# A change to a kernel

A Trainium2 kernel in raw Bass. Each change is traced through the code before it is run; then its result is given, and at the end why.

## The inputs

The reference program's inputs, by name, type and shape:

~~~text
x: float32 [2, 2048, 512]
ctx_2048: float32 [2, 128, 1024]
mask_S_fk1: float32 [2048]
mask_S_fk0: float32 [2048]
L0_xattn_Wq: float32 [512, 1024]
L0_xattn_Wk: float32 [1024, 1024]
L0_xattn_Wv: float32 [1024, 1024]
L0_xattn_Wo: float32 [1024, 512]
L0_xattn_bo: float32 [512]
L0_xattn_token_indices_A: int32 [2]
L0_xattn_token_indices_B: int32 [2]
L1_xattn_Wq: float32 [512, 1024]
L1_xattn_Wk: float32 [1024, 1024]
L1_xattn_Wv: float32 [1024, 1024]
L1_xattn_Wo: float32 [1024, 512]
L1_xattn_bo: float32 [512]
L1_xattn_token_indices_A: int32 [2]
L1_xattn_token_indices_B: int32 [2]
~~~

## The kernel

This version passes the check below. Parts that the changes do not touch are left out, as marked.

~~~python
from contextlib import ExitStack
import concourse.bass as bass
from concourse import mybir
F32 = mybir.dt.float32
F32R = mybir.dt.float32r
I32 = mybir.dt.int32
ALU = mybir.AluOpType
ACT = mybir.ActivationFunctionType
AX_X = mybir.AxisListType.X
P = 128
LAYERS = 2
SUPPRESS = 20.0
def two_cross_attentions(nc, xT, ctxT, masks, Wk, Wv, Wq, Wo, bo, idx, yT):
    C, ROWS = xT.shape
    CT, BT = ctxT.shape
    HW = masks.shape[1]
    INNER = Wk.shape[2]
    B = ROWS // HW
    T = BT // B
    NI = idx.shape[1] // (2 * LAYERS)
    D = 64
    H = INNER // D
    PAIRS = H // 2
    Q = 512
    NCH = ROWS // Q
    CPB = HW // Q
    TOTAL = LAYERS * NCH
    XT = C // P
    KTL = CT // P
    NB = Q // P
    SCALE = float(D) ** -0.5
    SUP = 64
    MRW = 96
# ... lines 34 to 41 stand in the diff
    with ExitStack() as ctx:
        def sb(name, shape, dt):
            return ctx.enter_context(nc.sbuf_tensor(name, shape, dt))
        def sem(name):
            return ctx.enter_context(nc.semaphore(name))
        wq_hi = sb("wq_hi", [P, PAIRS, XT, P], F32R)
        wq_lo = sb("wq_lo", [P, PAIRS, XT, P], F32R)
        wo_hi = sb("wo_hi", [P, 2, XT, 4, P], F32R)
        wo_lo = sb("wo_lo", [P, 2, XT, 4, P], F32R)
        km = sb("km", [P, H, T], F32R)
        kt = sb("kt", [P, H, T], F32R)
        v = sb("v", [P, INNER], F32)
        x_f = sb("x_f", [P, XT, Q], F32)
        x_hi = sb("x_hi", [P, XT, Q], F32R)
        x_lo = sb("x_lo", [P, XT, Q], F32R)
# ... lines 57 to 62 left out
        res = sb("res", [P, XT, Q], F32)
        w_st = sb("w_st", [P, 2, 4, P], F32)
        rec = sb("rec", [P, Q], F32)
        rec_hi = sb("rec_hi", [P, Q], F32R)
        rec_lo = sb("rec_lo", [P, Q], F32R)
        sup_c = sb("sup_c", [P, Q], F32R)
        mneg = sb("mneg", [P, 2, NB, 32], F32)
        ident = sb("ident", [P, P], F32)
        rsel = sb("rsel", [P, 4, P], F32R)
# ... lines 72 to 79 stand in the diff
        s_lo = [o_lo[:, 2 * i:2 * i + 2, :].rearrange("p a b -> p (a b)") for i in range(4)]
        k_hi = qt[:, :, :, :].rearrange("p a b n -> p (a b n)")
        k_lo = qe[:, :, :, :].rearrange("p a b n -> p (a b n)")
        v_s = probs[:, 0:2, :, :].rearrange("p b n c -> p b (n c)")
        tok = rec
        ind = probs[:, 2, :, :].rearrange("p a n -> p (a n)")
        ind_a, ind_b, ind_n = (ind[:, i * T:(i + 1) * T] for i in range(3))
        idx_f = ind[:, 3 * T:3 * T + 2 * LAYERS * NI]
        idx_w = ind[:, 3 * T + 32:3 * T + 32 + 2 * LAYERS * NI]
        row_s = ind[:, 3 * T + 64:3 * T + 128]
        ints = probs[:, 3, 0, :].bitcast(I32)
        ext = sup_c[:, :].rearrange("p (l a t) -> p l a t", l=LAYERS, a=2)
        MR = 2 * HW // P
        m_f, m_hi, m_lo = w_st[0:MR, 0, 0, :], rec_hi[0:MR, 0:P], rec_lo[0:MR, 0:P]
        banks = [ctx.enter_context(nc.psum_tensor(f"bank{i}", [P, 512], F32)) for i in range(8)]
        q_ps, bc_ps, out_ps = banks[0], banks[2], banks[3]
# ... lines 96 to 103 stand in the diff
        w_used = sem("w_used")
        k_hi_done = sem("k_hi_done")
        k_lo_done = sem("k_lo_done")
        k_out = sem("k_out")
        v_done = sem("v_done")
        v_out = sem("v_out")
        consts = sem("consts")
        pool_c = sem("pool_c")
        small_in = sem("small_in")
        sup_out = sem("sup_out")
        ext_out = sem("ext_out")
        x_in = sem("x_in")
        x_hi_done = sem("x_hi_done")
        x_lo_done = sem("x_lo_done")
        sup_in = sem("sup_in")
        km_in = [sem(f"km_in{i}") for i in range(2)]
        kt_in = [sem(f"kt_in{i}") for i in range(2)]
        v_in = [sem(f"v_in{i}") for i in range(2)]
        q_done = sem("q_done")
# ... lines 123 to 142 left out
        out_done = sem("out_done")
        res_done = sem("res_done")
        r_in = [sem(f"r_in{i}") for i in range(XT)]
        y_out = [sem(f"y_out{i}") for i in range(XT)]
        sl_in = [[sem(f"{w}_sl_in{i}") for i in range(2)] for w in ("wq", "wo")]
        sl_hi = [sem("wq_sl_hi"), sem("wo_sl_hi")]
        sl_lo = [sem("wq_sl_lo"), sem("wo_sl_lo")]
# ... lines 150 to 159 stand in the diff
                eng.wait_ge(s, count)
        def pair(g, s, off):
            i = s + off
            dg, i = i // PAIRS, i % PAIRS
            c = g + dg
            if isinstance(c, int) and not 0 <= c < TOTAL:
                return None
            return c * PAIRS + i, c, i
        def chunks(eng, step):
            for s in (6, 7):
                step(-1, s, 0)
            for layer in range(LAYERS):
                g0 = layer * NCH
                alone = range(2) if layer == 0 else range(g0, g0 + 1)
                for g in alone:
                    for s in range(PAIRS):
                        step(g, s, layer)
                with eng.Fori(alone[-1] + 1, g0 + NCH - 1) as g:
                    for s in range(PAIRS):
                        step(g, s, layer)
                for s in range(PAIRS):
                    step(g0 + NCH - 1, s, layer)
            for s in range(PAIRS):
                step(TOTAL, s, LAYERS - 1)
        def layer_of(g, layer):
# ... lines 185 to 228 stand in the diff
                need(sp, x_lo_done, XT * c)
                src = xT if layer == 0 else x1_d
                if layer:
                    for t in range(XT):
                        sp.wait_ge(y_out[t], 16 * (c - NCH + 1))
                col = (c - layer * NCH) * Q
                sp.dma_start(x_f[:, :, :], src[:, bass.ds(col, Q)].rearrange("(t p) n -> p t n", p=P)).then_inc(x_in, 16)
            def load_sup(c):
# ... lines 237 to 254 stand in the diff
                cs = slice(half * 512, (half + 1) * 512)
                sp.dma_start(v[:, cs], v_d[lb, :, cs]).then_inc(v_in[half], 16)
            def load_res(c, t, layer):
# ... lines 258 to 276 stand in the diff
                here = inside or 0 <= g < TOTAL
                before = inside or g >= 1
                if here and nxt:
                    if s == 0:
                        load_x(g + 1, layer_of(g + 1, layer))
# ... lines 282 to 310 stand in the diff
                    dst = yT if lc == LAYERS - 1 else x1_d
                    sp.wait_ge(res_done, PAIRS * c + s + 1)
                    sp.dma_start(dst[t * P:(t + 1) * P, bass.ds((c - lc * NCH + 1) * Q - Q, Q)], res[:, t, :]).then_inc(y_out[t], 16)
            chunks(sp, step)
            for t in range(XT):
# ... lines 316 to 326 stand in the diff
                            pe.wait_ge(k_lo_done, 4 * l)
                        for m in range(PAIRS):
                            for i, (wt, cx) in enumerate(parts):
                                mm = pe.matmul(banks[m // 2][:, (m % 2) * BT:(m % 2 + 1) * BT],
                                               wt[:, m * P:(m + 1) * P], cx[:, kk, :],
                                               start=(kk == 0 and i == 0 and m % 2 == 0),
                                               stop=(kk == KTL - 1 and i == 2), skip_group_check=True)
                    else:
                        if w == KTL and l:
                            pe.wait_ge(v_done, 4 * l)
                        for b in range(B):
                            for nh in range(2):
                                for i, (wt, cx) in enumerate(parts):
                                    mm = pe.matmul(banks[4 + 2 * b + nh][:, :], cx[:, kk, b * T:(b + 1) * T],
                                                   wt[:, nh * 512:(nh + 1) * 512],
# ... lines 342 to 354 stand in the diff
                    pe.wait_ge(mrow_done, 2 * k + h + 1)
                    need(pe, p_done, 2 * k + h - 1)
                    hd = 2 * i + h
                    pe.matmul(lg_ps[h][:, :], km[:, hd, :], qe[:, i % 2, h, :], start=True, stop=False)
                    pe.matmul(lg_ps[h][:, :], kt[:, hd, :], qt[:, i % 2, h, :], start=False, stop=True)\
                      .then_inc(lg_done, 1)
            def spread(k, c, i):
                if i % 4 == 0:
                    pe.wait_ge(rec_done, 2 * c + i // 4 + 1)
                need(pe, on_done, k)
                pe.matmul(bc_ps[:, :], rsel[:, i % 4, :], rec_hi[:, :], start=True, stop=False)
# ... lines 366 to 375 stand in the diff
                for n in range(NB):
                    mm = pe.matmul(mx_ps[h][:, n * T:(n + 1) * T], qe[:, i % 2, h, n * P:(n + 1) * P],
                                   km[:, 2 * i + h, :], start=True, stop=True)
# ... lines 379 to 384 left out
            def probs_v(k, c, i):
# ... lines 386 to 388 left out
                need(pe, oun_done, k)
                for h in range(2):
                    hd = 2 * i + h
                    mm = pe.matmul(pv_ps[h * D:(h + 1) * D, :], v[:, hd * D:(hd + 1) * D], probs[:, i % 4, h, :],
                                   start=True, stop=True)
                mm.then_inc(pv_done, 1)
            def denominators(k, c, i):
                rnd = (i // 2) % 2
                if rnd == 0:
                    need(pe, rec_raw, 2 * c + i // 4)
# ... lines 399 to 402 left out
            def project_q(k, c, i):
                if i == 0:
                    pe.wait_ge(x_hi_done, XT * (c + 1))
                if isinstance(c, int) and c == NCH:
                    pe.wait_ge(sl_lo[0], i + 1)
                need(pe, qhi_done, 2 * k)
                need(pe, qlo_done, 2 * k)
                n = 0
                for wt, xx in ((wq_hi, x_hi), (wq_lo, x_hi), (wq_hi, x_lo)):
                    if i == 0 and xx is x_lo:
                        pe.wait_ge(x_lo_done, XT * (c + 1))
                    for t in range(XT):
                        mm = pe.matmul(q_ps[:, :], wt[:, i, t, :], xx[:, t, :], start=(n == 0), stop=(n == 3 * XT - 1))
                        n += 1
# ... lines 417 to 424 stand in the diff
                        pe.wait_ge(o_done, PAIRS * c + 4 * hf + kk + 1)
                    for n, (wt, oo) in enumerate(((wo_hi, o_hi), (wo_lo, o_hi), (wo_hi, o_lo))):
                        mm = pe.matmul(out_ps[:, :], wt[:, hf, t, kk, :], oo[:, 4 * hf + kk, :],
                                       start=(kk == 0 and n == 0), stop=(kk == 3 and n == 2))
                mm.then_inc(out_done, 1)
            def step(g, s, layer):
                now, ahead, far = pair(g, s, 0), pair(g, s, 1), pair(g, s, AHEAD)
                last, norm, unit = pair(g, s, -1), pair(g, s, -NORM), pair(g, s, -PAIRS)
# ... lines 433 to 444 left out
                if unit:
                    project_out(*unit, layer_of(unit[1], layer))
                if ahead:
                    turn_maxima(*ahead)
                if far:
                    project_q(*far)
# ... lines 451 to 500 stand in the diff
                    nc.scalar.activation(probs[:, i % 4, h, :], lg_ps[h][:, :], ACT.Exp).then_inc(p_done, 1)
            def q_dup(k, c, i):
                act.wait_ge(qhi_done, 2 * k + 2)
                nc.scalar.copy(qt[0:D, i % 2, :, :], qe[0:D, i % 2, :, :]).then_inc(qdup_done, 1)
            def copy_o(k, c, i):
                act.wait_ge(pv_done, k + 1)
                need(act, o_done, k - 3)
                nc.scalar.copy(o_f[:, i % 4, :], pv_ps[:, :]).then_inc(oun_done, 1)
            def max_rows(k, c, i):
# ... lines 510 to 525 stand in the diff
                    q_hi(*ahead)
                if now:
                    exps(*now)
                if ahead:
                    q_dup(*ahead)
                if s == 6 and (not isinstance(g, int) or 0 <= g < TOTAL - 1):
                    split_x(g + 1)
                if ahead:
                    max_rows(*ahead)
                if last:
# ... lines 536 to 544 stand in the diff
            chain = [0]
            def link(ins):
# ... lines 547 to 569 stand in the diff
                    link(nc.vector.scalar_tensor_tensor(out=dst, in0=row_s[:, 0:1], scalar=float(hi), in1=dst,
                                                        op0=ALU.is_lt, op1=ALU.mult))
                for n, lo in enumerate((SUP, SUP + 2)):
                    is_row(row_s[:, 1 + n:2 + n], lo, lo + 2)
                for h in range(2):
                    is_row(row_s[:, 3 + h:4 + h], MRW + h, MRW + h + 1)
                for n in range(4):
                    for h in range(2):
                        r = 32 * (2 * (n % 2) + h) + n // 2
                        c0 = 5 + 2 * n + h
# ... lines 580 to 626 stand in the diff
                for h in range(2):
                    dve.wait_ge(qhi_done, 2 * k + h + 1)
                    need(dve, lg_done, 2 * k + h - 3)
                    nc.vector.tensor_tensor(qt[D:P, i % 2, h, :], q_ps[h * D:(h + 1) * D, :], qe[0:D, i % 2, h, :],
                                            ALU.subtract).then_inc(qlo_done, 1)
            def row_max(k, c, i, h):
                dve.wait_ge(mx_done, 2 * k + h + 1)
                if h == 0:
                    need(dve, mt_done, k - 1)
                nc.vector.tensor_reduce(mneg[:, i % 2, :, h], mx_ps[h][:, :].rearrange("p (n t) -> p n t", t=T), AX_X,
                                        ALU.max, negate=True).then_inc(mred_done, 1)
            def normalise(k, c, i):
                dve.wait_ge(bc_done, k + 1)
                dve.wait_ge(oun_done, k + 1)
                nc.vector.tensor_tensor(o_f[:, i % 4, :], o_f[:, i % 4, :], bc_ps[:, :], ALU.mult).then_inc(on_done, 1)
            def split_o(k, c, i):
                need(dve, out_done, PAIRS * c + 4 * (i // 4) - 4)
# ... lines 644 to 646 left out
                nc.vector.tensor_tensor(o_lo[:, i, :], o_f[:, i % 4, :], o_hi[:, i, :], ALU.subtract).then_inc(o_done, 1)
            def reciprocals(k, c, i):
# ... lines 649 to 651 left out
                need(dve, bc_done, 4 * n)
# ... lines 653 to 655 left out
                nc.vector.tensor_tensor(rec_lo[:, :], rec[:, :], rec_hi[:, :], ALU.subtract).then_inc(rec_done, 1)
            def add_out(k, c, i, lc):
                hf, t = i // 4, i % 4
                dve.wait_ge(out_done, k + 1)
                if hf == 0:
                    dve.wait_ge(r_in[t], 16 * (c + 1))
                    ins = nc.vector.scalar_tensor_tensor(out=res[:, t, :], in0=out_ps[:, :], scalar=bo_s[:, lc, t:t + 1],
                                                         in1=res[:, t, :], op0=ALU.add, op1=ALU.add)
                else:
# ... lines 665 to 678 stand in the diff
                    q_lo(*ahead)
                    row_max(*ahead, 0)
                if norm and s % 4 == 0:
# ... lines 682 to 685 left out
                if s == 6 and (not isinstance(g, int) or 0 <= g < TOTAL - 1):
                    split_x(g + 1)
# ... lines 688 to 690 left out
                if last and last[2] % 4 == 3:
                    reciprocals(*last)
                if unit:
# ... lines 694 to 702 stand in the diff
            nc.gpsimd.iota(ints[:, 64:64 + T], pattern=[[1, T]], base=0, channel_multiplier=0).then_inc(pool_c, 1)
            nc.gpsimd.iota(ints[:, 32:33], pattern=[[0, 1]], base=0, channel_multiplier=1).then_inc(pool_c, 1)
            nc.gpsimd.memset(mneg[:, :, :, :], 0.0).then_inc(pool_c, 1)
            for r in range(2):
                nc.gpsimd.memset(ssel[:, r, 0:1], 1.0 - r).then_inc(pool_c, 1)
                nc.gpsimd.memset(ssel[:, r, 1:2], float(r)).then_inc(pool_c, 1)
# ... lines 709 to 719 stand in the diff
            pool.wait_ge(k_out, 16 * K_STORES * LAYERS)
            def rows(k, c, i):
                need(pool, lg_done, 2 * k - 2)
                if i == 0:
                    pool.wait_ge(sup_in, 16 * (c + 1))
                for h in range(2):
                    src = sup_c[SUP:P, :].bitcast(F32)
                    nc.gpsimd.tensor_tensor(qe[SUP:P, i % 2, h, :], src, src, ALU.add).then_inc(mz_done, 1)
            def step(g, s, layer):
                far = pair(g, s, AHEAD)
                if far:
                    rows(*far)
            chunks(pool, step)
def kernel(**inputs):
# ... lines 734 to 739 left out
    arrays = {
        "xT": np.ascontiguousarray(a["x"].reshape(Bn * HWn, Cn).T),
        "ctxT": np.ascontiguousarray(a["ctx_2048"].reshape(-1, a["ctx_2048"].shape[-1]).T),
        "masks": np.stack([a["mask_S_fk1"], a["mask_S_fk0"]]),
        "Wk": np.stack([a[l + "Wk"] for l in lay]),
        "Wv": np.stack([a[l + "Wv"] for l in lay]),
        "Wq": np.stack([a[l + "Wq"] for l in lay]),
        "Wo": np.stack([a[l + "Wo"] for l in lay]),
        "bo": np.ascontiguousarray(np.stack([a[l + "bo"] for l in lay]).reshape(-1, P).T),
        "idx": np.concatenate([a[l + "token_indices_" + s] for l in lay for s in "AB"])[None, :],
    }
    nc = bacc.Bacc("TRN2", target_bir_lowering=False, num_devices=1)
    args = [nc.dram_tensor(n, x.shape, mybir.dt.from_np(x.dtype), kind="ExternalInput").ap() for n, x in arrays.items()]
    yT = nc.dram_tensor("yT", (Cn, Bn * HWn), F32, kind="ExternalOutput").ap()
# ... lines 754 to 756 left out
~~~

## The check

Each version is built for the chip and then run in the instruction-level simulator with its race detector on. The run must end, and the outputs must be finite and agree with the reference within bounds. A version can fail by a data race, a semaphore race, a deadlock, NaN or inf, wrong values, a read of memory that it has not written, or a refusal by the build. The simulator fills memory that was never written with NaN and refuses most reads of bytes that still belong to an earlier tile.

## Change 1, to the kernel above

~~~diff
--- before.py
+++ after.py
@@ -34,8 +34,9 @@
     AHEAD = 2
     NORM = 5
     assert T == P and PAIRS == 8 and XT == 4 and NB == 4 and NCH == 8 and B == 2
-    km_d = nc.dram_tensor("km_d", (LAYERS * B, P, H * T), F32, kind="Internal").ap()
-    kt_d = nc.dram_tensor("kt_d", (LAYERS * B, P, H * T), F32, kind="Internal").ap()
+    kh_d = nc.dram_tensor("kh_d", (LAYERS * B, P, PAIRS * T), F32, kind="Internal").ap()
+    kl_d = nc.dram_tensor("kl_d", (LAYERS * B, P, PAIRS * T), F32, kind="Internal").ap()
+    ext_d = nc.dram_tensor("ext_d", (LAYERS, P - SUP, H * T), F32, kind="Internal").ap()
     v_d = nc.dram_tensor("v_d", (LAYERS * B, T, INNER), F32, kind="Internal").ap()
     sup_d = nc.dram_tensor("sup_d", (4, HW), F32, kind="Internal").ap()
     x1_d = nc.dram_tensor("x1_d", (C, ROWS), F32, kind="Internal").ap()
@@ -72,8 +73,8 @@
         ssel = sb("ssel", [P, 2, 32], F32)
         bo_s = sb("bo_s", [P, LAYERS, XT], F32)
         c_f = x_f[:, :, :].rearrange("p a (b n) -> p (a b) n", n=BT)
-        c_hi = x_hi[:, :, :].rearrange("p a (b n) -> p (a b) n", n=BT)
-        c_lo = x_lo[:, :, :].rearrange("p a (b n) -> p (a b) n", n=BT)
+        c_hi = wo_hi[:, 0, :, :, :].rearrange("p a b n -> p (a b n)").rearrange("p (k n) -> p k n", n=BT)
+        c_lo = wo_lo[:, 0, :, :, :].rearrange("p a b n -> p (a b n)").rearrange("p (k n) -> p k n", n=BT)
         stage = [res[:, 0:2, :], res[:, 2:4, :], o_f[:, 0:2, :], o_f[:, 2:4, :]]
         stage = [s.rearrange("p a b -> p (a b)") for s in stage]
         s_hi = [o_hi[:, 2 * i:2 * i + 2, :].rearrange("p a b -> p (a b)") for i in range(4)]
@@ -96,8 +97,9 @@
         lg_ps = [banks[4], banks[5]]
         mx_ps = [banks[1], lg_ps[1]]
         pv_ps, sum_ps = banks[6], banks[7]
-        c_in = sem("c_in")
-        c_split = sem("c_split")
+        c_in = [sem(f"c_in{i}") for i in range(4)]
+        c_hi_done = sem("c_hi_done")
+        c_lo_done = sem("c_lo_done")
         w_in = [sem(f"w_in{i}") for i in range(4)]
         w_hi_done = sem("w_hi_done")
         w_lo_done = sem("w_lo_done")
@@ -150,10 +152,14 @@
         block = ctx.enter_context(nc.Block())
         W_TILES = 2 * KTL
         KV = LAYERS * W_TILES
-        K_STORES = 3 * 2 * B
-        EXTRA = 8
-        BIAS_STEPS = 4
-        DVE_CONSTS = BIAS_STEPS + 5 + 8 + 24 + LAYERS * (2 * (1 + 2 * NI) + 2 + 4)
+        K_STORES = 2 * B
+        TILES = [(0, w) for w in range(W_TILES)]
+        for w in range(W_TILES):
+            TILES.append((1, w))
+            if w % 4 == 3:
+                TILES.append((None, w // 4))
+        BIAS_STEPS = 3 + 8 + 24 + 2 + 4
+        DVE_CONSTS = BIAS_STEPS + LAYERS * (2 * (1 + 2 * NI) + 2 + 4)
         POOL_CONSTS = 10
         def need(eng, s, count):
             if not isinstance(count, int) or count > 0:
@@ -185,44 +191,17 @@
             return g // NCH if isinstance(g, int) else layer
         @block.sync
         def _(sp):
-            sp.dma_start(c_f, ctxT.rearrange("(k p) n -> p k n", p=P)).then_inc(c_in, 16)
-            def w_load(w, l):
-                need(sp, w_lo_done, l * W_TILES + w - 3)
+            def w_load(n):
+                need(sp, w_lo_done, n - 3)
+                l, w = TILES[n]
                 kk = w % KTL
-                src = (Wk if w < KTL else Wv)[l, kk * P:(kk + 1) * P, :]
-                sp.dma_start(stage[w % 4], src).then_inc(w_in[w % 4], 16)
-            def layer_loads(l, first):
-                for w in range(W_TILES):
-                    w_load(w, l)
-                    if w == 1 and first:
-                        sp.dma_start(m_f, masks.rearrange("a (r n) -> (a r) n", n=P)).then_inc(small_in, 16)
-                        sp.dma_start(ints[:, 0:2 * LAYERS * NI],
-                                     idx.partition_broadcast(P)).then_inc(small_in, 16)
-                        sp.dma_start(bo_s[:, :, :], bo.rearrange("p (l t) -> p l t", t=XT)).then_inc(small_in, 16)
-                    if w == W_TILES - 4:
-                        need(sp, k_hi_done, 4 * (l + 1))
-                        need(sp, k_lo_done, 4 * (l + 1))
-                        for part, dst, row in ((k_hi, km_d, 0), (k_lo, kt_d, 0), (k_hi, kt_d, D)):
-                            src = part.bitcast(F32).rearrange("p (m b t) -> p m b t", m=PAIRS, b=B)
-                            for b in range(B):
-                                rows = dst[l * B + b, row:row + D, :].rearrange("d (m h t) -> d m h t", h=2, t=T)
-                                for h in range(2):
-                                    sp.dma_start(rows[:, :, h, :], src[h * D:(h + 1) * D, :, b, :]).then_inc(k_out, 16)
-            layer_loads(0, True)
-            layer_loads(1, False)
-            for j in range(8):
-                need(sp, w_lo_done, KV + j - 3)
-                if j < 4:
-                    src, dst = Wq[0, j * P:(j + 1) * P, :], stage[j % 4]
-                else:
-                    src = Wo[0, (j - 4) * 2 * P:(j - 3) * 2 * P, :].rearrange("(a p) n -> p a n", p=P)
-                    dst = stage[j % 4].rearrange("p (a n) -> p a n", a=2)
-                sp.dma_start(dst, src).then_inc(w_in[j % 4], 16)
-            sp.wait_ge(consts, BIAS_STEPS)
-            for i, part in enumerate((m_hi, m_lo)):
-                for a in range(2):
-                    sp.dma_start(sup_d[2 * a + i, :].rearrange("(r n) -> r n", n=P),
-                                 part[a * MR // 2:(a + 1) * MR // 2, :].bitcast(F32)).then_inc(sup_out, 16)
+                src = Wq[0, w * P:(w + 1) * P, :] if l is None else (Wk if w < KTL else Wv)[l, kk * P:(kk + 1) * P, :]
+                sp.dma_start(stage[n % 4], src).then_inc(w_in[n % 4], 16)
+            for i in range(4):
+                ks = slice(2 * i, 2 * i + 2)
+                sp.dma_start(c_f[:, ks, :], ctxT[2 * i * P:(2 * i + 2) * P, :].rearrange("(k p) n -> p k n", p=P))\
+                  .then_inc(c_in[i], 16)
+                w_load(i)
             def index(value):
                 return value if isinstance(value, int) else sp.snap(value)
             def load_x(c, layer):
@@ -237,18 +216,21 @@
                 at = index(c % CPB)
                 need(sp, mz_done, 2 * PAIRS * c)
                 sp.dma_start(sup_c[SUP:SUP + 4, :].bitcast(F32), sup_d[:, bass.ds(at * Q, Q)]).then_inc(sup_in, 16)
-            def load_k(c, half):
+            def load_k(c, half, layer):
                 lb = index(c // CPB)
                 need(sp, lg_done, 2 * (PAIRS * (c - 1) + 4 * (half + 1)))
+                heads = slice(half * 8, half * 8 + 8)
                 hs = slice(half * 8 * T, (half + 1) * 8 * T)
-                dst = km[:, half * 8:half * 8 + 8, :].rearrange("p h t -> p (h t)").bitcast(F32)
-                if isinstance(c, int) and c == 0:
-                    sp.dma_start(dst[SUP:P, :], km_d[lb, SUP:P, hs]).then_inc(km_in[half], 16)
-                else:
-                    sp.dma_start(dst[SUP:SUP + 4, :], km_d[lb, SUP:SUP + 4, hs]).then_inc(km_in[half], 16)
-                sp.dma_start(dst[0:D, :], km_d[lb, 0:D, hs]).then_inc(km_in[half], 16)
-                sp.dma_start(kt[:, half * 8:half * 8 + 8, :].rearrange("p h t -> p (h t)").bitcast(F32),
-                             kt_d[lb, :, hs]).then_inc(kt_in[half], 16)
+                ms = slice(half * 4 * T, (half + 1) * 4 * T)
+                end = P if isinstance(c, int) and c == 0 else SUP + 4
+                sp.dma_start(km[SUP:end, heads, :].rearrange("p h t -> p (h t)").bitcast(F32),
+                             ext_d[layer, 0:end - SUP, hs]).then_inc(km_in[half], 16)
+                for dst, k_d, done in ((km[0:D, heads, :], kh_d, km_in), (kt[0:D, heads, :], kl_d, kt_in),
+                                       (kt[D:P, heads, :], kh_d, kt_in)):
+                    dst = dst.rearrange("d (m h) t -> d h m t", h=2).bitcast(F32)
+                    for h in range(2):
+                        sp.dma_start(dst[:, h, :, :], k_d[lb, h * D:(h + 1) * D, ms].rearrange("d (m t) -> d m t", t=T))\
+                          .then_inc(done[half], 16)
             def load_v(c, half):
                 lb = index(c // CPB)
                 need(sp, pv_done, PAIRS * (c - 1) + 4 * (half + 1))
@@ -258,19 +240,42 @@
                 need(sp, y_out[t], 16 * c)
                 src = xT if layer == 0 else x1_d
                 sp.dma_start(res[:, t, :], src[t * P:(t + 1) * P, bass.ds((c - layer * NCH + 1) * Q - Q, Q)]).then_inc(r_in[t], 16)
-            sp.wait_ge(c_split, 4)
-            load_x(0, 0)
+            for n in range(4, len(TILES)):
+                w_load(n)
+                l, w = TILES[n]
+                if n == 6:
+                    sp.wait_ge(c_lo_done, 4)
+                    load_x(0, 0)
+                if n == 8:
+                    sp.wait_ge(consts, BIAS_STEPS)
+                    for i, part in enumerate((m_hi, m_lo)):
+                        for a in range(2):
+                            sp.dma_start(sup_d[2 * a + i, :].rearrange("(r n) -> r n", n=P),
+                                         part[a * MR // 2:(a + 1) * MR // 2, :].bitcast(F32)).then_inc(sup_out, 16)
+                if l is not None and w == W_TILES - 3:
+                    for part, dst, split in ((k_hi, kh_d, k_hi_done), (k_lo, kl_d, k_lo_done)):
+                        sp.wait_ge(split, 4 * (l + 1))
+                        for b in range(B):
+                            sp.dma_start(dst[l * B + b, :, :].rearrange("p (m t) -> p m t", t=T),
+                                         part.rearrange("p (m b t) -> p m b t", b=B, t=T)[:, :, b, :].bitcast(F32))\
+                              .then_inc(k_out, 16)
+                if l == 1 and w == 1:
+                    sp.wait_ge(k_out, 16 * K_STORES)
+                    sp.wait_ge(ext_out, 16 * LAYERS)
+                    load_k(0, 0, 0)
+                if l == 1 and w == 2:
+                    load_k(0, 1, 0)
+                if l == 1 and w == 5:
+                    sp.wait_ge(v_out, 16)
+                    load_v(0, 0)
+                    load_v(0, 1)
+                if l == 1 and w == 6:
+                    sp.wait_ge(sup_out, 16 * 4)
+                    sp.wait_ge(pool_c, POOL_CONSTS)
+                    load_sup(0)
             sp.wait_ge(k_out, 16 * K_STORES * LAYERS)
-            sp.wait_ge(ext_out, 16 * LAYERS * B)
-            load_k(0, 0)
-            load_k(0, 1)
-            sp.wait_ge(v_out, 16 * B * LAYERS)
-            load_v(0, 0)
-            load_v(0, 1)
-            sp.wait_ge(sup_out, 16 * 4)
-            sp.wait_ge(pool_c, POOL_CONSTS)
-            load_sup(0)
-            sp.wait_ge(w_lo_done, KV + EXTRA)
+            sp.wait_ge(v_out, 16 * LAYERS)
+            sp.wait_ge(w_lo_done, len(TILES))
             def step(g, s, layer):
                 inside = not isinstance(g, int)
                 nxt = inside or g + 1 < TOTAL
@@ -282,29 +287,30 @@
                     if s == 5:
                         load_sup(g + 1)
                     if s == 4:
-                        load_k(g + 1, 0)
+                        load_k(g + 1, 0, layer_of(g + 1, layer))
                     if s == 5:
                         load_v(g + 1, 0)
                 if here and before:
                     if s == 0:
-                        load_k(g, 1)
+                        load_k(g, 1, layer_of(g, layer))
                     if s == 1:
                         load_v(g, 1)
                 if before and s == 0:
                     load_res(g - 1, XT - 1, layer_of(g - 1, layer))
                 if here and s >= 5:
                     load_res(g, s - 5, layer_of(g, layer))
-                if here and isinstance(g, int):
+                if isinstance(g, int):
                     if g == NCH - 1:
                         need(sp, sl_lo[0], s - 1)
                         sp.dma_start(w_st[:, s % 2, :, :], Wq[1, :, s * P:(s + 1) * P].rearrange("(k p) n -> p k n", p=P))\
                           .then_inc(sl_in[0][s % 2], 16)
-                    if g == NCH:
-                        if s == 0:
+                    if g in (0, NCH):
+                        l = g // NCH
+                        if l and s == 0:
                             sp.wait_ge(sl_lo[0], PAIRS)
-                        need(sp, sl_lo[1], s - 1)
+                        need(sp, sl_lo[1], l * PAIRS + s - 1)
                         hf, t = s // 4, s % 4
-                        src = Wo[1, hf * 4 * P:(hf + 1) * 4 * P, t * P:(t + 1) * P]
+                        src = Wo[l, hf * 4 * P:(hf + 1) * 4 * P, t * P:(t + 1) * P]
                         sp.dma_start(w_st[:, s % 2, :, :], src.rearrange("(k p) n -> p k n", p=P)).then_inc(sl_in[1][s % 2], 16)
                 if before and s >= 4:
                     t, c, lc = s - 4, g - 1, layer_of(g - 1, layer)
@@ -316,11 +322,12 @@
                 sp.wait_ge(y_out[t], 16 * TOTAL)
         @block.tensor
         def _(pe):
-            pe.wait_ge(c_split, 4)
             for l in range(LAYERS):
                 for w in range(W_TILES):
                     n, kk, sl = l * W_TILES + w, w % KTL, w % 4
-                    pe.wait_ge(w_lo_done, n + 1)
+                    if not l and w < KTL and w % 2 == 0:
+                        pe.wait_ge(c_lo_done, w // 2 + 1)
+                    pe.wait_ge(w_lo_done, TILES.index((l, w)) + 1)
                     parts = ((s_hi[sl], c_hi), (s_lo[sl], c_hi), (s_hi[sl], c_lo))
                     if w < KTL:
                         if w == 0 and l:
@@ -342,13 +349,12 @@
                                                    start=(kk == 0 and i == 0), stop=(kk == KTL - 1 and i == 2))
                     mm.then_inc(w_used, 1)
             pe.wait_ge(k_lo_done, 4 * LAYERS)
-            pe.wait_ge(v_done, 4 * LAYERS)
-            pe.wait_ge(w_lo_done, KV + EXTRA)
+            pe.wait_ge(w_lo_done, len(TILES))
             pe.wait_ge(consts, DVE_CONSTS)
             pe.wait_ge(pool_c, POOL_CONSTS)
             def logits(k, c, i):
                 if i % 4 == 0:
-                    pe.wait_ge(kt_in[i // 4], 16 * (c + 1))
+                    pe.wait_ge(kt_in[i // 4], 64 * (c + 1))
                 pe.wait_ge(qdup_done, k + 1)
                 for h in range(2):
                     pe.wait_ge(qlo_done, 2 * k + h + 1)
@@ -366,10 +372,12 @@
                 pe.matmul(bc_ps[:, :], rsel[:, i % 4, :], rec_lo[:, :], start=False, stop=True).then_inc(bc_done, 1)
             def maxima(k, c, i, h):
                 if i % 4 == 0 and h == 0:
-                    pe.wait_ge(km_in[i // 4], 32 * (c + 1))
+                    pe.wait_ge(km_in[i // 4], 48 * (c + 1))
                 if h == 0:
                     pe.wait_ge(mz_done, 2 * k + 2)
                     need(pe, mrow_done, 2 * k)
+                elif isinstance(k, int) and k == 0:
+                    pe.wait_ge(v_done, 4 * LAYERS)
                 else:
                     need(pe, p_done, 2 * k)
                 pe.wait_ge(qhi_done, 2 * k + h + 1)
@@ -417,8 +425,7 @@
                 mm.then_inc(q_done, 1)
             def project_out(k, c, i, lc):
                 hf, t = i // 4, i % 4
-                if lc:
-                    pe.wait_ge(sl_lo[1], i + 1)
+                pe.wait_ge(sl_lo[1], lc * PAIRS + i + 1)
                 need(pe, res_done, k)
                 for kk in range(4):
                     if t == 0:
@@ -451,50 +458,52 @@
             chunks(pe, step)
         @block.scalar
         def _(act):
-            act.wait_ge(c_in, 16)
-            nc.scalar.copy(c_hi[:, 0:4, :], c_f[:, 0:4, :]).then_inc(c_split, 1)
-            nc.scalar.copy(c_hi[:, 4:8, :], c_f[:, 4:8, :]).then_inc(c_split, 1)
-            for n in range(KV + EXTRA):
-                l, w, sl = n // W_TILES, n % W_TILES, n % 4
+            act.dma_start(m_f, masks.rearrange("a (r n) -> (a r) n", n=P)).then_inc(small_in, 16)
+            act.dma_start(ints[:, 0:2 * LAYERS * NI], idx.partition_broadcast(P)).then_inc(small_in, 16)
+            act.dma_start(bo_s[:, :, :], bo.rearrange("p (l t) -> p l t", t=XT)).then_inc(small_in, 16)
+            def split_x(c):
+                act.wait_ge(x_in, 16 * (c + 1))
+                need(act, q_done, PAIRS * c)
+                for t in range(XT):
+                    nc.scalar.copy(x_hi[:, t, :], x_f[:, t, :]).then_inc(x_hi_done, 1)
+            for n, (l, w) in enumerate(TILES):
+                sl = n % 4
+                if n < 4:
+                    act.wait_ge(c_in[n], 16)
+                    nc.scalar.copy(c_hi[:, 2 * n:2 * n + 2, :], c_f[:, 2 * n:2 * n + 2, :]).then_inc(c_hi_done, 1)
                 act.wait_ge(w_in[sl], 16 * (n // 4 + 1))
-                if n < KV:
-                    need(act, w_used, n - 3)
-                    nc.scalar.copy(s_hi[sl], stage[sl]).then_inc(w_hi_done, 1)
+                if l is not None:
+                    need(act, w_used, l * W_TILES + w - 3)
+                    nc.scalar.copy(s_hi[w % 4], stage[sl]).then_inc(w_hi_done, 1)
                 else:
-                    j = n - KV
-                    if j < 4:
-                        dst = wq_hi[:, :, j, :]
-                        src = stage[sl].rearrange("p (m c) -> p m c", c=P)
-                    else:
-                        dst = wo_hi[:, (j - 4) // 2, :, 2 * (j % 2):2 * (j % 2) + 2, :]
-                        src = stage[sl].rearrange("p (a t c) -> p t a c", a=2, c=P)
-                    nc.scalar.copy(dst, src).then_inc(w_hi_done, 1)
-                if n < KV and w == KTL + 1:
+                    nc.scalar.copy(wq_hi[:, :, w, :], stage[sl].rearrange("p (m c) -> p m c", c=P)).then_inc(w_hi_done, 1)
+                if l == 1 and w == 2:
+                    split_x(0)
+                if l is not None and w == KTL + 1:
                     act.wait_ge(w_used, l * W_TILES + KTL)
                     if l:
                         act.wait_ge(k_out, 16 * K_STORES * l)
                     for m in range(4):
                         nc.scalar.mul(k_hi[:, m * 512:(m + 1) * 512], banks[m][:, :], SCALE).then_inc(k_hi_done, 1)
-                if n in (W_TILES + 1, KV + 1):
-                    lv = n // W_TILES - 1
+                if (l, w) == (1, 1) or n == len(TILES) - 1:
+                    lv = int(w != 1)
                     act.wait_ge(w_used, (lv + 1) * W_TILES)
                     if lv:
-                        act.wait_ge(v_out, 16 * B * lv)
+                        act.wait_ge(v_out, 16 * lv)
                     for m in range(4):
                         nc.scalar.copy(v_s[:, m // 2, (m % 2) * 512:(m % 2 + 1) * 512], banks[4 + m][:, :]).then_inc(v_done, 1)
                     act.wait_ge(v_done, 4 * (lv + 1))
-                    for b in range(B):
-                        act.dma_start(v_d[lv * B + b, :, :], v_s[:, b, :]).then_inc(v_out, 16)
+                    act.dma_start(v_d[lv * B:(lv + 1) * B, :, :].rearrange("b t n -> t b n"), v_s).then_inc(v_out, 16)
             act.wait_ge(k_out, 16 * K_STORES * LAYERS)
-            act.wait_ge(v_out, 16 * B * LAYERS)
-            act.wait_ge(w_used, KV)
-            act.wait_ge(w_lo_done, KV + EXTRA)
+            act.wait_ge(w_lo_done, len(TILES))
             def q_hi(k, c, i):
                 act.wait_ge(q_done, k + 1)
                 for h in range(2):
                     need(act, lg_done, 2 * k + h - 3)
                     nc.scalar.copy(qe[0:D, i % 2, h, :], q_ps[h * D:(h + 1) * D, :]).then_inc(qhi_done, 1)
             def exps(k, c, i):
+                if isinstance(k, int) and k == 0:
+                    act.wait_ge(v_out, 16 * LAYERS)
                 need(act, sum_done, PAIRS // 2 * c + i // 2 - 1)
                 for h in range(2):
                     act.wait_ge(lg_done, 2 * k + h + 1)
@@ -510,16 +519,10 @@
                 act.wait_ge(mt_done, k + 1)
                 for h in range(2):
                     nc.scalar.copy(qe[MRW:P, i % 2, h, :], mx_ps[0][0:32, :]).then_inc(mrow_done, 1)
-            def split_x(c):
-                act.wait_ge(x_in, 16 * (c + 1))
-                need(act, q_done, PAIRS * c)
-                for t in range(XT):
-                    nc.scalar.copy(x_hi[:, t, :], x_f[:, t, :]).then_inc(x_hi_done, 1)
             def slice_hi(which, n, slot, dst, s_used, used):
                 act.wait_ge(sl_in[which][slot], 16 * (n // 2 + 1))
                 act.wait_ge(s_used, used)
                 nc.scalar.copy(dst, w_st[:, slot, :, :]).then_inc(sl_hi[which], 1)
-            split_x(0)
             def step(g, s, layer):
                 now, ahead, last = pair(g, s, 0), pair(g, s, 1), pair(g, s, -1)
                 if ahead:
@@ -536,9 +539,11 @@
                     copy_o(*last)
                 if isinstance(g, int) and g == NCH - 1:
                     slice_hi(0, s, s % 2, wq_hi[:, s, :, :], q_done, PAIRS * g + s + 1)
+                if isinstance(g, int) and g == 0:
+                    slice_hi(1, s, s % 2, wo_hi[:, s // 4, s % 4, :, :], w_used, KV)
                 if isinstance(g, int) and g == NCH:
                     for n in ([s - 1] if s else []) + ([s] if s == PAIRS - 1 else []):
-                        slice_hi(1, n, n % 2, wo_hi[:, n // 4, n % 4, :, :], out_done, PAIRS * (g - 1) + n + 1)
+                        slice_hi(1, PAIRS + n, n % 2, wo_hi[:, n // 4, n % 4, :, :], out_done, PAIRS * (g - 1) + n + 1)
             chunks(act, step)
         @block.vector
         def _(dve):
@@ -547,23 +552,16 @@
                 chain[0] += 1
                 ins.then_inc(consts, 1)
                 dve.wait_ge(consts, chain[0])
-            dve.wait_ge(c_split, 2)
-            for i in range(2):
-                nc.vector.tensor_tensor(c_lo[:, 4 * i:4 * i + 4, :], c_f[:, 4 * i:4 * i + 4, :],
-                                        c_hi[:, 4 * i:4 * i + 4, :], ALU.subtract).then_inc(c_split, 1)
             def bias_rows():
-                dve.wait_ge(small_in, 16 * 3)
                 rows = m_f
                 link(nc.vector.tensor_scalar(rows, rows, -1.0, 1.0, ALU.mult, ALU.add))
                 link(nc.vector.tensor_scalar(rows, rows, -SUPPRESS / 2, None, ALU.mult))
                 link(nc.vector.tensor_copy(m_hi, rows))
                 link(nc.vector.tensor_tensor(m_lo, rows, m_hi, ALU.subtract))
-            def const_tables():
+            def selectors():
                 dve.wait_ge(pool_c, 2)
-                link(nc.vector.tensor_copy(idx_f, ints[:, 0:2 * LAYERS * NI]))
                 link(nc.vector.tensor_copy(tok[:, 0:T], ints[:, 64:64 + T]))
                 link(nc.vector.tensor_copy(row_s[:, 0:1], ints[:, 32:33]))
-                link(nc.vector.tensor_scalar(idx_w, idx_f, float(T), None, ALU.add))
                 link(nc.vector.tensor_scalar(ident[:, :], tok[:, 0:P], row_s[:, 0:1], None, ALU.is_equal))
                 def is_row(dst, lo, hi):
                     link(nc.vector.tensor_scalar(dst, row_s[:, 0:1], float(lo), None, ALU.is_ge))
@@ -580,47 +578,55 @@
                         is_row(row_s[:, c0:c0 + 1], r, r + 1)
                         link(nc.vector.tensor_scalar(rsel[:, n, h * D:(h + 1) * D], tok[:, 0:D], 0.0,
                                                      row_s[:, c0:c0 + 1], ALU.mult, ALU.add))
-                for l in range(LAYERS):
-                    for a, dst in enumerate((ind_a, ind_b)):
-                        link(nc.vector.memset(dst, 0.0))
-                        for n in range(NI):
-                            at = (2 * l + a) * NI + n
-                            for col in (idx_f, idx_w):
-                                link(nc.vector.scalar_tensor_tensor(out=dst, in0=tok[:, 0:T], scalar=col[:, at:at + 1],
-                                                                    in1=dst, op0=ALU.is_equal, op1=ALU.max))
-                    link(nc.vector.tensor_scalar(ind_n, ind_b, -1.0, 1.0, ALU.mult, ALU.add))
-                    link(nc.vector.tensor_tensor(ind_a, ind_a, ind_n, ALU.mult))
-                    for h in range(2):
-                        link(nc.vector.tensor_scalar(ind_n, ind_a, row_s[:, 1:2], row_s[:, 3 + h:4 + h], ALU.mult, ALU.add))
-                        link(nc.vector.scalar_tensor_tensor(out=ext[:, l, h, :], in0=ind_b, scalar=row_s[:, 2:3], in1=ind_n,
-                                                            op0=ALU.mult, op1=ALU.add))
-            for n in range(KV + EXTRA):
-                l, w, sl = n // W_TILES, n % W_TILES, n % 4
+            def token_set(l, a, dst):
+                link(nc.vector.memset(dst, 0.0))
+                for n in range(NI):
+                    at = (2 * l + a) * NI + n
+                    for col in (idx_f, idx_w):
+                        link(nc.vector.scalar_tensor_tensor(out=dst, in0=tok[:, 0:T], scalar=col[:, at:at + 1],
+                                                            in1=dst, op0=ALU.is_equal, op1=ALU.max))
+            def indicators(l):
+                link(nc.vector.tensor_scalar(ind_n, ind_b, -1.0, 1.0, ALU.mult, ALU.add))
+                link(nc.vector.tensor_tensor(ind_a, ind_a, ind_n, ALU.mult))
+                for h in range(2):
+                    link(nc.vector.tensor_scalar(ind_n, ind_a, row_s[:, 1:2], row_s[:, 3 + h:4 + h], ALU.mult, ALU.add))
+                    link(nc.vector.scalar_tensor_tensor(out=ext[:, l, h, :], in0=ind_b, scalar=row_s[:, 2:3], in1=ind_n,
+                                                        op0=ALU.mult, op1=ALU.add))
+            def split_x(c):
+                for t in range(XT):
+                    dve.wait_ge(x_hi_done, XT * c + t + 1)
+                    nc.vector.tensor_tensor(x_lo[:, t, :], x_f[:, t, :], x_hi[:, t, :], ALU.subtract).then_inc(x_lo_done, 1)
+            selectors()
+            for n, (l, w) in enumerate(TILES):
+                sl = n % 4
+                if n < 4:
+                    dve.wait_ge(c_hi_done, n + 1)
+                    ks = slice(2 * n, 2 * n + 2)
+                    nc.vector.tensor_tensor(c_lo[:, ks, :], c_f[:, ks, :], c_hi[:, ks, :], ALU.subtract).then_inc(c_lo_done, 1)
                 dve.wait_ge(w_hi_done, n + 1)
-                if n < KV:
-                    nc.vector.tensor_tensor(s_lo[sl], stage[sl], s_hi[sl], ALU.subtract).then_inc(w_lo_done, 1)
+                if l is not None:
+                    nc.vector.tensor_tensor(s_lo[w % 4], stage[sl], s_hi[w % 4], ALU.subtract).then_inc(w_lo_done, 1)
                 else:
-                    j = n - KV
-                    if j < 4:
-                        dst, hi = wq_lo[:, :, j, :], wq_hi[:, :, j, :]
-                        src = stage[sl].rearrange("p (m c) -> p m c", c=P)
-                        nc.vector.tensor_tensor(dst, src, hi, ALU.subtract).then_inc(w_lo_done, 1)
-                    else:
-                        a0 = 2 * (j % 2)
-                        dst = wo_lo[:, (j - 4) // 2, :, a0:a0 + 2, :]
-                        hi = wo_hi[:, (j - 4) // 2, :, a0:a0 + 2, :]
-                        src = stage[sl].rearrange("p (a t c) -> p t a c", a=2, c=P)
-                        nc.vector.tensor_tensor(dst, src, hi, ALU.subtract).then_inc(w_lo_done, 1)
-                if n == 3:
+                    nc.vector.tensor_tensor(wq_lo[:, :, w, :], stage[sl].rearrange("p (m c) -> p m c", c=P), wq_hi[:, :, w, :],
+                                            ALU.subtract).then_inc(w_lo_done, 1)
+                if n == 4:
+                    dve.wait_ge(small_in, 16 * 3)
+                    link(nc.vector.tensor_copy(idx_f, ints[:, 0:2 * LAYERS * NI]))
+                    link(nc.vector.tensor_scalar(idx_w, idx_f, float(T), None, ALU.add))
                     bias_rows()
-                if n == 5:
-                    const_tables()
-                if n < KV and w == KTL + 1:
+                if l == 0 and w in (5, 8, 11, 14):
+                    a = (w - 5) // 3
+                    token_set(a // 2, a % 2, (ind_a, ind_b)[a % 2])
+                    if a % 2:
+                        indicators(a // 2)
+                if l == 1 and w == 2:
+                    split_x(0)
+                if l is not None and w == KTL + 1:
                     for m in range(4):
                         dve.wait_ge(k_hi_done, 4 * l + m + 1)
-                        nc.vector.scalar_tensor_tensor(out=k_lo[:, m * 512:(m + 1) * 512], in0=banks[m][:, :], scalar=SCALE,
-                                                       in1=k_hi[:, m * 512:(m + 1) * 512], op0=ALU.mult,
-                                                       op1=ALU.subtract).then_inc(k_lo_done, 1)
+                        ms = slice(m * 512, (m + 1) * 512)
+                        nc.vector.scalar_tensor_tensor(out=k_lo[:, ms], in0=banks[m][:, :], scalar=SCALE, in1=k_hi[:, ms],
+                                                       op0=ALU.mult, op1=ALU.subtract).then_inc(k_lo_done, 1)
             assert chain[0] == DVE_CONSTS, chain[0]
             dve.wait_ge(k_out, 16 * K_STORES * LAYERS)
             def q_lo(k, c, i):
@@ -665,14 +671,9 @@
                     dve.wait_ge(res_done, k - 3)
                     ins = nc.vector.tensor_tensor(res[:, t, :], out_ps[:, :], res[:, t, :], ALU.add)
                 ins.then_inc(res_done, 1)
-            def split_x(c):
-                for t in range(XT):
-                    dve.wait_ge(x_hi_done, XT * c + t + 1)
-                    nc.vector.tensor_tensor(x_lo[:, t, :], x_f[:, t, :], x_hi[:, t, :], ALU.subtract).then_inc(x_lo_done, 1)
             def slice_lo(which, n, slot, dst, hi):
                 dve.wait_ge(sl_hi[which], n + 1)
                 nc.vector.tensor_tensor(dst, w_st[:, slot, :, :], hi, ALU.subtract).then_inc(sl_lo[which], 1)
-            split_x(0)
             def step(g, s, layer):
                 ahead, last, norm, unit = pair(g, s, 1), pair(g, s, -1), pair(g, s, -NORM), pair(g, s, -PAIRS)
                 if ahead:
@@ -694,9 +695,11 @@
                     add_out(*unit, layer_of(unit[1], layer))
                 if isinstance(g, int) and g == NCH - 1:
                     slice_lo(0, s, s % 2, wq_lo[:, s, :, :], wq_hi[:, s, :, :])
+                if isinstance(g, int) and g == 0:
+                    slice_lo(1, s, s % 2, wo_lo[:, s // 4, s % 4, :, :], wo_hi[:, s // 4, s % 4, :, :])
                 if isinstance(g, int) and g == NCH:
                     for n in ([s - 1] if s else []) + ([s] if s == PAIRS - 1 else []):
-                        slice_lo(1, n, n % 2, wo_lo[:, n // 4, n % 4, :, :], wo_hi[:, n // 4, n % 4, :, :])
+                        slice_lo(1, PAIRS + n, n % 2, wo_lo[:, n // 4, n % 4, :, :], wo_hi[:, n // 4, n % 4, :, :])
             chunks(dve, step)
         @block.gpsimd
         def _(pool):
@@ -709,11 +712,10 @@
                 nc.gpsimd.memset(ssel[:, r, 2:32], 1.0 - r).then_inc(pool_c, 1)
             pool.wait_ge(consts, DVE_CONSTS)
             for l in range(LAYERS):
-                for b in range(B):
-                    rows = km_d[l * B + b, SUP:P, :].rearrange("p (m n) -> p m n", m=PAIRS)
-                    src = ext[SUP:P, l, :, :].bitcast(F32).rearrange("p a t -> p (a t)").unsqueeze(1).to_broadcast([P - SUP, PAIRS, 2 * T])
-                    pool.dma_start(rows, src).then_inc(ext_out, 16)
-            pool.wait_ge(ext_out, 16 * LAYERS * B)
+                rows = ext_d[l, :, :].rearrange("p (m n) -> p m n", m=PAIRS)
+                src = ext[SUP:P, l, :, :].bitcast(F32).rearrange("p a t -> p (a t)").unsqueeze(1).to_broadcast([P - SUP, PAIRS, 2 * T])
+                pool.dma_start(rows, src).then_inc(ext_out, 16)
+            pool.wait_ge(ext_out, 16 * LAYERS)
             pool.wait_ge(pool_c, POOL_CONSTS - 1)
             nc.gpsimd.memset(sup_c[SUP:P, :].bitcast(F32), 0.0).then_inc(pool_c, 1)
             pool.wait_ge(pool_c, POOL_CONSTS)
~~~

### Trace

1. Hunks in order.
- DRAM: `km_d`/`kt_d` become `kh_d`/`kl_d` (pair layout) and `ext_d`.
- Context split moves from `x_hi`/`x_lo` to `wo_hi[:,0]`/`wo_lo[:,0]`.
- `c_in` becomes four semaphores; `c_split` becomes `c_hi_done`/`c_lo_done`.
- `K_STORES`=4, `TILES`, `BIAS_STEPS`=41.
- SP: interleaved loads, early `load_x/k/v/sup`, new `load_k`, `Wo` slices at g=0.
- PE: waits by `TILES.index`, `kt_in` 64, `km_in` 48, `v_done` moved into `maxima`, `sl_lo[1]` waited for both layers.
- ACT: small loads, `TILES` loop, early `split_x(0)`, one `v_d` store per layer, `v_out` moved into `exps`, `slice_hi` at g=0.
- DVE: `selectors`, `token_set`, `indicators`, early `split_x(0)`, `slice_lo` at g=0.
- Pool: stores to `ext_d`, `ext_out` to 32.

2. `TILES` by hand, with eight context tiles (`c_in` has 4 groups of two, so KTL=8 and W_TILES=16). n=0..15 are (0,0..15); 16..19 are (1,0..3); 20 is (None,0); 21..24 are (1,4..7); 25 is (None,1); 26..29; 30; 31..34 are (1,12..15); 35 is (None,3). There are 36 tiles. `stage[n % 4]` is reloaded after `w_lo_done >= n-3`, so tile n-4 was subtracted, which itself follows its copy. Can `s_hi[w % 4]` be overwritten early once n and w diverge? At (1,4), n=21, ACT waits `w_used >= 16+4-3=17`, so (1,0), the last user of slot 0, is consumed. PE uses `sl = w % 4`, and its `w_lo_done` wait is index+1 = 22. DVE writes `s_lo[w % 4]` after that ACT copy. The slots agree.

3. Context buffers. `wo_hi[:,0]` holds 4*4*128 = 2048 columns and the context needs 8*256 = 2048. Chunk i arrives on `c_in[i]`; ACT copies it and DVE subtracts it in tiles 0..3. PE at w=0,2,4,6 waits `c_lo_done` 1,2,3,4, which covers kk = w and w+1. Does `load_x(0, 0)` overwrite `c_f` early? It waits `c_lo_done` 4, and every subtraction follows its copy. Does the g=0 slice overwrite live context? `slice_hi(1, s, ..., w_used, KV)` waits for 32 matmul groups, and DVE's `wo_lo` write follows `sl_hi[1]`. `x_hi`/`x_lo` no longer alias the context, so `split_x(0)` at (1,2) touches only its own data.

4. Constant chain. `selectors`: 3 links, four `is_row` calls of 2 = 8, then eight rounds of 3 = 24, giving 35. At n==4, two index links and four bias links reach 41 = `BIAS_STEPS`. SP's wait at n==8 therefore sees `m_hi`/`m_lo` finished; the w_load(4) that DVE needs was issued earlier. The w=5,8,11,14 calls give a=0..3: `ind_a`, then `ind_b` with indicators(0), then the same for layer 1. The total equals `DVE_CONSTS`. `idx_f` is written at n==4, before its use at w=5, and each link is waited on. The iota columns are covered by `pool_c` 2, and the masks, ids and `bo_s` by `small_in` 48.

5. `m_f` lives in `w_st` slot 0. Could the g=0 s=0 `Wo` load overwrite it? SP has passed `consts >= 41`, after its last read. `rec_hi`/`rec_lo` are read by the sup stores; `load_sup(0)` waits `sup_out` 64, and the reciprocals come downstream of its data through pool, PE and DVE.

6. K path. `k_hi` columns are m*256+b*128+t. The store takes `[:, :, b, :]` into `kh_d[l*B+b]`, partitions h*64+d, columns m*128+t. The load of half h0 puts rows h*D..(h+1)*D, columns of four pairs, into heads 2m+h. `km[0:D]` gets hi, `kt[0:D]` lo and `kt[D:P]` hi, matching the `qe`, `qt` operands. Partition stays dim 0 on the SBUF side. Stores per layer: 2 parts times B=2 = 4, matching `K_STORES`.

7. `ext_d` row r is partition 64+r. At c=0, rows 64..127 are loaded; later only 64..67. Are rows 96, 97 still right in layer 1? They come from `row_s[:, 3 + h:4 + h]`, which does not depend on the layer, so they are. The layer argument for g=7 is `layer_of(8)` = 1; inside a Fori, g+1 stays in the same layer.
Counts: `km_in` gets 1+2 = 3 DMAs = 48, `kt_in` 4 = 64, both as waited. Chunk 1's loads wait `lg_done` 8, after PE has passed the chunk 0 waits. The Trainium skill (DMA page) warns that partial increments of two DMAs sharing a semaphore can fill a count; here each wait asks for the complete sum before any later DMA can be issued.

8. Early reads of DRAM. SP at n=17 waits `k_out` 64: only layer 0 stores are issued by then, so this is the full count. `ext_out` 32 depends on DVE tile 14, already loaded. At (1,5) SP waits `v_out` 16; ACT issues the second store only after waiting `v_out` 16, so no mixture can meet it. Layer 1 stores go to indices 2 and 3, disjoint from the loads of index 0. `load_sup(0)` waits `pool_c` 10, after the memset that follows the ext stores.

9. Reuse of `k_hi`/`k_lo` (`qt`/`qe`). At (1,9) ACT waits `k_out` 64, and DVE follows through `k_hi_done` 4l+m+1. In the main part ACT, DVE and Pool each wait `k_out` 128.

10. PSUM and `v_done`. K banks 0..3 are free at `k_lo_done` 8, and each lo read follows its hi read. V banks 4..7 are being copied by ACT at n=35 while PE may start. Which first PE access hits them? `project_q` uses bank 0 and `maxima` h=0 bank 1; h=1 uses bank 5 and for k==0 waits `v_done` 8. k is a Python int there, since step(-1,7) gives (0,0,0). Logits, sums and pv come later in PE's order. The tail of `maxima` and the call order in `step` are left out; the visible transposed maximum is read from `mx_ps[0]`, bank 1.
`probs[:, 0:2]` is read by the V store until `v_out` 32; `exps` waits this at k==0, the first write of `probs`. `probs[:, 2]` and `ints` were released by PE's `consts` wait ahead of `lg_done`.

11. End of the loading phase: can ACT and PE wait on each other? ACT at n=35 needs `w_used` 32. PE's last group needs `w_lo_done` 35, from tile 34, before ACT stops. PE's preamble does not need `v_done`. SP's store at (0,13) waits `k_lo_done` 4, produced in tile 9, already loaded. No cycle there.

12. `Wo` slices at g=0. SP's s=2 load waits `sl_lo[1] >= 1`, so slot 0 is free. `sl_in` counts are 16*(s//2+1). At g=8 indices are 8+n: slot 0 waits 16*5, and SP s=0 waits `sl_lo[1] >= 7`, slice 6, the last slot 0 user. The g=7 `Wq` load at s=0 has no slice wait; is slice 6 of g=0 finished? SP waited `res_done` in g>=1, which DVE issues after its g=0 slices, so yes. `project_out` at g=1 waits i+1, at g=9 and on 8+i+1; at g=8 its unit is layer 0 and ACT's overwrite waits `out_done`.
Could SP stall at g=0? At s=5 `load_sup(1)` needs `mz_done` 16, so `lg_done` 12, logits k=5, which need ACT and DVE work of steps up to (0,4) and slices up to 3, issued already. At s=4, `load_k(1, 0, ...)` needs `lg_done` 8, from k=3. `if isinstance(g, int)` without `here` adds nothing at g=-1 or 16.

13. Operands. The V store maps [128,2,1024] to [128,2,1024] without a cast; ACT and SP queues carry only plain copies; bitcasts are 4-byte to 4-byte. Growth is DRAM views and four semaphores.

14. Nothing found closes as a fault. The riskiest new access is `maxima` writing bank 5 while ACT may still copy V out; `pe.wait_ge(v_done, 4 * LAYERS)` at k==0 closes it, with the left-out call order as the remaining doubt. The forecast is a pass.

Verdict before the run: it passes the check (chance of passing: 85 in 100).

### Result

The version passed the check.

## Why change 1 passed

A near version failed with a data race:

~~~text
RaceCondition: Single-core race (core 0)
WRITE(rec_hi) without proper synchronization with prior op READ(rec_hi) that updates sup_out to 16, but this WRITE only waited on sup_out >= 0. The prior op is SDMA packets on HWDGE queue of SP (qSPDynamicHW) engines 0,1,2,3,4,5,6,7,8,9,10,11,12,13,14,15 (#14 on engine 0).
Prior Instruction I-73 :  SP DMACopy wait:S[consts]>=4 out=[dt.float32@sup_d_set:[[128, 16], [1, 128]]] in=[dt.float32@rec_hi_set:[[512, 16], [1, 128]]] queue=qSPDynamicHW mode=Copy oob_is_err=True cce_op=AluOpType.bypass single_packet=False ant_dge_precooked=True  update:S[sup_out]+=16
[cut]
~~~

From that version to this one:

~~~diff
--- before.py
+++ after.py
@@ -159,6 +159,6 @@
             if w % 4 == 3:
                 TILES.append((None, w // 4))
-        BIAS_STEPS = 4
-        DVE_CONSTS = BIAS_STEPS + 5 + 8 + 24 + LAYERS * (2 * (1 + 2 * NI) + 2 + 4)
+        BIAS_STEPS = 3 + 8 + 24 + 2 + 4
+        DVE_CONSTS = BIAS_STEPS + LAYERS * (2 * (1 + 2 * NI) + 2 + 4)
         POOL_CONSTS = 10
         def need(eng, s, count):
~~~

The change moves the DVE constant chain: `selectors()` now runs before the tile loop and `bias_rows()` only at `n == 4`. Every `link` increments the one semaphore `consts`, so a count stands for a position in that chain. `selectors()` makes 3 + 8 + 24 = 35 increments, the two index links bring 37, and the four bias links bring 41. `BIAS_STEPS = 3 + 8 + 24 + 2 + 4` is 41, so `sp.wait_ge(consts, BIAS_STEPS)` holds the `sup_d` stores until `m_hi` and `m_lo` are written.

The near version kept `BIAS_STEPS = 4`. Its message shows the store waiting `S[consts]>=4`, which the first four selector links meet. The tile wait does not help: `w_load(8)` needs `w_lo_done` 5, and `bias_rows()` follows that increment. The store can read `rec_hi` before or during the write. The message cuts off the writer; likely it is `link(nc.vector.tensor_copy(m_hi, rows))`, which waits on no `sup_out`.

Both totals are 41 before the `LAYERS` term, so `DVE_CONSTS` and the assert cannot catch this. In the kernel before the change, `bias_rows()` came first in the chain, and 4 was right. The rule, that the count must cover the producing increment, comes from the code; the message confirms the race.

The trace in hindsight. The forecast was right. Step 4 decided it: it recounts 35, then 41, and ties 41 to finished `m_hi`/`m_lo`, the very point where the near version broke. Step 14 ranked bank 5 as the riskiest access instead; no run shows what its `v_done` line prevents.

Step 7 is false in "Chunk 1's loads wait `lg_done` 8": that holds for half 0, while half 1 waits 2*(0 + 4*2) = 16. The conclusion there stands.

Step 12 calls slice 6 of g=0 "the last slot 0 user" before g=8. That is true only among the `Wo` slices: the `Wq` slice 6 of g=7 uses slot 0 later, and `sp.wait_ge(sl_lo[0], PAIRS)` covers it. Step 11's "PE's preamble does not need `v_done`" holds only for the waits after the tile loop: inside it, at (1,8), PE waits `v_done` 4, which ACT supplies at (1,1). Neither point changes the conclusion.

Step 10 rested partly on left-out lines for the order of the `maxima` calls and the later use of banks 6 and 7. The pass settles that doubt for the simulator's race detector, not for the chip.

To carry over. When links of a chain counted on one semaphore are reordered, recount each intermediate wait constant up to its producer's increment; an unchanged total and a passing assert do not check it.
